# A change to a kernel

A Trainium2 kernel in Tile. Each change is traced through the code before it is run; then its result is given, and at the end why.

## The inputs

From the reference program:

~~~python
kernel_name = 'mk_gnn_ffn_d1_gnn_r8_6b59af'
~~~

The reference program's inputs, by name, type and shape:

~~~text
x: float32 [1250, 512]
src: int32 [20000]
dst: int32 [20000]
L0_gnn_Wq: float32 [512, 2048]
L0_gnn_bq: float32 [2048]
L0_gnn_Wk: float32 [512, 2048]
L0_gnn_bk: float32 [2048]
L0_gnn_Wv: float32 [512, 2048]
L0_gnn_bv: float32 [2048]
L0_gnn_Wskip: float32 [512, 2048]
L0_gnn_bskip: float32 [2048]
L0_gnn_Wlin: float32 [2048, 512]
L0_gnn_blin: float32 [512]
L0_gnn_gamma: float32 [512]
L0_gnn_beta: float32 [512]
L0_ffn_and_w1: float32 [160, 160]
L0_ffn_and_b1: float32 [160]
L0_ffn_and_w2: float32 [160, 160]
L0_ffn_and_b2: float32 [160]
L0_ffn_or_w1: float32 [160, 160]
L0_ffn_or_b1: float32 [160]
L0_ffn_or_w2: float32 [160, 160]
L0_ffn_or_b2: float32 [160]
L0_ffn_xor_w1: float32 [160, 160]
L0_ffn_xor_b1: float32 [160]
L0_ffn_xor_w2: float32 [160, 160]
L0_ffn_xor_b2: float32 [160]
~~~

## The kernel

This version passes the check below. Parts that the changes do not touch are left out, as marked.

~~~python
from contextlib import ExitStack
import concourse.bass as bass
import concourse.tile as tile
from concourse import mybir
from concourse._compat import with_exitstack
F = mybir.dt.float32
R = mybir.dt.float32r
H = mybir.dt.float16
B = mybir.dt.bfloat16
I = mybir.dt.int32
AF = mybir.ActivationFunctionType
OP = mybir.AluOpType
AX = mybir.AxisListType
N, D, NH, HC, E = 1250, 512, 4, 2048, 20000
KC = D // 128
TN = 125
NT = N // TN
GD = 8
EW = 128
NB = E // EW
NC, CN, CG = 4, 313, 44
NG = NC * CG
NQ = NG // 4
NS = NG * GD
NU = NS // 128
PAIRS = [(0,)] + [(t, t + 1) for t in range(1, NU, 2)]
EPS = 1e-5
BIG = 1e30
ROUND = float(1.5 * 2 ** 23)
def rows(ap, offset, pattern):
    return bass.AP(tensor=ap.tensor, offset=ap.offset + offset, ap=pattern)
@with_exitstack
def graph_ffn(ctx, tc, x, src, dst, WqT, WkT, WvT, WskT, Wlin, bias4, blin,
              gamma, beta, w1e, w2c, b2c, out):
    nc = tc.nc
    pe, act, dve, pool, sp = nc.tensor, nc.scalar, nc.vector, nc.gpsimd, nc.sync
    const = ctx.enter_context(tc.tile_pool(name="const", bufs=1))
    dram = ctx.enter_context(tc.tile_pool(name="dram", bufs=1, space=bass.MemoryType.DRAM))
    PS = bass.MemoryType.PSUM
    def copy_act(o, i, **k):
        act.activation(o, i, AF.Identity, **k)
    def mm3(o, lh, ll, rh, rl, first, last):
        pe.matmul(o, lh, rh, start=first, stop=False)
        pe.matmul(o, lh, rl, start=False, stop=False)
        pe.matmul(o, ll, rh, start=False, stop=last)
    table = dram.tile([N, 2 * D], H, name="table")
    dstp = dram.tile([NB + 2, EW], I, name="dstp")
    srcp = dram.tile([NB + 2, EW], I, name="srcp")
    pd = dram.tile([10, 128], F, name="pd")
    bnd = dram.tile([2, 256], F, name="bnd")
    reld = dram.tile([2, 128, EW], H, name="reld")
    idxT = const.tile([128, 256], I, name="idxT")
    jp = idxT[:, :128]
    pool.iota(jp, pattern=[[1, 128]], base=0, channel_multiplier=-1)
    identf = const.tile([128, 128], F, name="identf")
    dve.tensor_scalar(identf, jp, 0.0, None, op0=OP.is_equal)
    identh = const.tile([128, 128], H, name="identh")
    dve.tensor_scalar(identh, jp, 0.0, None, op0=OP.is_equal)
    pid = const.tile([128, 1], I, name="pid")
    pool.iota(pid, pattern=[[1, 1]], base=0, channel_multiplier=1)
    t8 = const.tile([128, 2], I, name="t8")
    dve.tensor_scalar(t8[:, 0:1], pid, 2, 7, op0=OP.logical_shift_right, op1=OP.bitwise_and)
    dve.tensor_scalar(t8[:, 1:2], pid, 3, None, op0=OP.bitwise_and)
    drow = const.tile([128, 1], F, name="drow")
    dve.tensor_copy(drow, t8[:, 0:1])
    hcol = const.tile([128, 1], F, name="hcol")
    dve.tensor_copy(hcol, t8[:, 1:2])
    h4 = const.tile([128, NH], F, name="h4")
    pool.iota(h4, pattern=[[1, NH]], base=0, channel_multiplier=0, allow_small_or_imprecise_dtypes=True)
    hmask = const.tile([128, NH], F, name="hmask")
    dve.tensor_scalar(hmask, h4, hcol, None, op0=OP.is_equal)
    s32 = const.tile([128, 4], I, name="s32")
    dve.tensor_scalar(s32[:, 0:1], pid, 31, None, op0=OP.bitwise_and)
    dve.tensor_scalar(s32[:, 1:2], pid, 5, None, op0=OP.logical_shift_right)
    s32f = const.tile([128, 2], F, name="s32f")
    dve.tensor_copy(s32f, s32[:, :2])
    selq = const.tile([128, 128], F, name="selq")
    pool.iota(selq, pattern=[[1, 32], [0, NH]], base=0, channel_multiplier=0, allow_small_or_imprecise_dtypes=True)
    dve.tensor_scalar(selq, selq, s32f[:, 0:1], None, op0=OP.is_equal)
    blk = const.tile([128, 4], F, name="blk")
    dve.tensor_scalar(blk, h4, s32f[:, 1:2], None, op0=OP.is_equal)
    zer = const.tile([128, 16], F, name="zer")
    dve.memset(zer, 0.0)
    g8 = const.tile([128, 2], F, name="g8")
    pool.iota(g8, pattern=[[128 * GD, 2]], base=0, channel_multiplier=GD, allow_small_or_imprecise_dtypes=True)
    d8 = const.tile([128, GD], F, name="d8")
    pool.iota(d8, pattern=[[1, GD]], base=0, channel_multiplier=0, allow_small_or_imprecise_dtypes=True)
    nthr = const.tile([128, 10], F, name="nthr")
    pool.iota(nthr, pattern=[[128, 10]], base=0, channel_multiplier=1, allow_small_or_imprecise_dtypes=True)
    w16 = const.tile([128, 4, 16], F, name="w16")
    pool.iota(w16, pattern=[[0, 4], [1, 16]], base=-16, channel_multiplier=0, allow_small_or_imprecise_dtypes=True)
    i16 = const.tile([128, 16], F, name="i16")
    pool.iota(i16, pattern=[[1, 16]], base=0, channel_multiplier=0, allow_small_or_imprecise_dtypes=True)
    gam = const.tile([128, D], F, name="gam")
    bet = const.tile([128, D], F, name="bet")
    w2b = const.tile([128, 480], F, name="w2b")
    b2b = const.tile([128, 2, 3], F, name="b2b")
    w18 = const.tile([18, 480], R, name="w18")
    bvW = const.tile([128, D], F, name="bvW")
    c0b = const.tile([128, D], F, name="c0b")
    slot = const.tile([128, 3, 16], F, name="slot")
    sloti = const.tile([128, 2, 16], I, name="sloti")
    seen = const.tile([1, 1], I, name="seen")
    sbT = const.tile([128, 4, NU], F, name="sbT")
    nrm = const.tile([128, NH, 2, 3], F, name="nrm")
    nrv = const.tile([128, 3, NH, 2], F, name="nrv")
    scA = const.tile([128, 2, NH], F, name="scA")
    scM = const.tile([128, 2, NH + 1], F, name="scM")
    scB = const.tile([128, 4, NH], F, name="scB")
    scR = const.tile([128, 3], F, name="scR")
    scO = const.tile([128, 2], F, name="scO")
    scZ = const.tile([128, NH], F, name="scZ")
    ubs = const.tile([128, KC, NH], F, name="ubs")
    bqk = const.tile([128, NH], F, name="bqk")
    XN = {c: const.tile([128, 2 * KC, 256], H, name=f"xn{c}") for c in range(2)}
    XV = {}
    m16 = ctx.enter_context(tc.tile_pool(name="m16", bufs=1, side="right"))
    mhi = m16.tile([128, KC, NH + 1, D], H, name="mhi")
    mlo = m16.tile([128, KC, NH + 1, D], H, name="mlo")
    a16p = ctx.enter_context(ExitStack())
    a16 = a16p.enter_context(tc.tile_pool(name="a16", bufs=1, side="right"))
    ahi = a16.tile([128, KC, NH, D], H, name="ahi")
    alo = a16.tile([128, KC, NH, D], H, name="alo")
    wb16 = a16.tile([128, KC, 2, NH], H, name="wb16")
    psp = ctx.enter_context(ExitStack())
    ps = psp.enter_context(tc.tile_pool(name="ps", bufs=1, space=PS))
    stg = ctx.enter_context(ExitStack())
    st = stg.enter_context(tc.tile_pool(name="st", bufs=4, side="left"))
    s1p = stg.enter_context(ExitStack())
    s1 = s1p.enter_context(tc.tile_pool(name="s1", bufs=1, side="left"))
    ones = st.tile([128, 128], F, name="ones", bufs=1)
    dve.memset(ones, 1.0)
    def bank(k, shape, dt=F):
        return ps.tile(shape, dt, name=f"b{k}" if k < 7 else "misc")
    squares = []
    def load_pair(w, r0, side, sq, bias=(), diag=None):
        raw = st.tile([128, 2, D], F, name="raw", bufs=3)
        sp.dma_start(raw, w[r0:r0 + 256, :].rearrange("(t p) d -> p t d", p=128))
        if diag is not None:
            for t in range(2):
                v = raw[:, t, (diag + t) * 128:(diag + t + 1) * 128]
                dve.tensor_add(v, v, identf)
        hi = st.tile([128, 2, D], R, name=side + "hi")
        lo = st.tile([128, 2, D], R, name=side + "lo")
        copy_act(hi, raw)
        (pool if w in (WskT,Wlin) else dve).tensor_sub(lo, raw, hi.bitcast(F))
        squares.append((raw, sq))
        for b in bias:
            bias_sum(b[0], raw, *b[1:])
        return hi, lo
    def square():
        while squares:
            raw, sq = squares.pop(0)
            jk = st.tile([128, 2 * D], B, name="jk", bufs=1)
            act.activation(jk, raw.rearrange("p t d -> p (t d)"), AF.Square, accum_out=sq)
    bqs = st.tile([128, NH, KC, 16], R, name="bqs", bufs=1)
    bks = st.tile([128, NH, KC, 16], R, name="bks", bufs=1)
    blr = st.tile([1, D], F, name="blr", bufs=1)
    pool.dma_start(blr, blin)
    brow = s1.tile([64, 128], F, name="pk")
    pool.dma_start(brow, bias4)
    last = s1.tile([1, NB], I, name="last")
    pool.dma_start(last, rows(dst, EW - 1, [[E, 1], [EW, NB]]))
    NPAD = (NB + 2) * EW - E
    pool.dma_start(dstp.rearrange("(o a) b -> o (a b)", o=1)[:, :E], dst.rearrange("(o a) -> o a", o=1))
    pool.dma_start(srcp.rearrange("(o a) b -> o (a b)", o=1)[:, :E], src.rearrange("(o a) -> o a", o=1))
    padi = s1.tile([1, 2, 2 * EW], I, name="cur")
    pool.memset(padi[:, 0], 2000)
    pool.memset(padi[:, 1], 0)
    for k, e in enumerate((dstp, srcp)):
        pool.dma_start(e.rearrange("(o a) b -> o (a b)", o=1)[:, E:], padi[:, k, :NPAD])
    pcol = bank(7, [128, 64])
    pe.transpose(pcol, brow, identf[:64, :64])
    colf = s1.tile([128, 4, NH, KC], F, name="colf")
    dve.tensor_copy(colf.rearrange("p a b c -> p (a b c)"), pcol)
    zb = s1.tile([128, NH * KC * 16], F, name="oth")
    dve.memset(zb, 0.0)
    for v, tl in ((0, bqs), (1, bks)):
        dve.tensor_copy(tl.rearrange("p a b c -> p (a b c)"), zb)
        for h in range(NH):
            r = 8 * v + 2 * h
            dve.tensor_copy(tl[:, h, :, r], colf[:, v, h, :])
            dve.tensor_sub(tl[:, h, :, r + 1], colf[:, v, h, :], tl.bitcast(F)[:, h, :, r])
    def bias_sum(acc, raw, v, h, c):
        for t in range(2):
            b = colf[:, v, h, c + t:c + t + 1]
            if h == c == t == 0:
                dve.tensor_scalar(acc, raw[:, t], b, None, op0=OP.mult)
            else:
                dve.scalar_tensor_tensor(acc, raw[:, t], b, acc, op0=OP.mult, op1=OP.add)
    bsq = s1.tile([128, 3, NH, KC], F, name="bsq")
    dve.tensor_mul(bsq[:, :2], colf[:, :2], colf[:, :2])
# ... lines 193 to 196 left out
    bqc = s1.tile([128, NH], F, name="bqc")
    dve.tensor_reduce(bqc, bsq[:, 2], axis=AX.X, op=OP.add)
    def bound(dst, k, a, b):
        t = s1.tile([128, 4], F, name="bnd", bufs=2)
        ti = t.bitcast(I)
        dve.tensor_mul(t[:, 0:1], a, b)
        dve.tensor_scalar(t[:, 0:1], t[:, 0:1], 1e-30, 1e30, op0=OP.max, op1=OP.min)
        dve.tensor_scalar(ti[:, 1:2], ti[:, 0:1], 23, None, op0=OP.logical_shift_right)
        dve.tensor_scalar(ti[:, 1:2], ti[:, 1:2], 129.0, None, op0=OP.add)
        di = dst.bitcast(I)
        dve.tensor_scalar(di[:, 1, k:k + 1], ti[:, 1:2], 1, 23, op0=OP.logical_shift_right,
                          op1=OP.logical_shift_left)
        dve.tensor_scalar(di[:, 0, k:k + 1], di[:, 1, k:k + 1], -1.0, float((254 + 15) << 23), op0=OP.mult,
                          op1=OP.add)
    def sums(src_, n, k=7):
        p = bank(k, [128, n])
        pe.matmul(p, ones, src_, start=True, stop=True)
        return p
    def newton(v, y, a):
        dve.tensor_scalar(y.bitcast(I), v.bitcast(I), 1, None, op0=OP.logical_shift_right)
        dve.tensor_scalar(y.bitcast(I), y.bitcast(I), -1.0, float(0x5F3759DF), op0=OP.mult, op1=OP.add)
        c = 1.0
        for _ in range(3):
            if v.shape[-1] == 1:
                dve.scalar_tensor_tensor(a, y, v, y, op0=OP.mult, op1=OP.mult)
            else:
                dve.tensor_mul(a, y, y)
                dve.tensor_mul(a, a, v)
            dve.scalar_tensor_tensor(y, a, 3.0 * c * c, y, op0=OP.subtract, op1=OP.mult)
            c *= -2.0 * c * c
        return 1.0 / c
    def norm_in():
        XS = {}
        def load(b):
            if b < NT // 2:
                XS[b] = s1.tile([TN, 2, D], F, name="xs", bufs=2)
                pool.dma_start(XS[b], x[2 * b * TN:2 * (b + 1) * TN, :].rearrange("(t p) d -> p t d", p=TN))
# ... lines 234 to 236 left out
        for b in range(NT // 2):
            mv = s1.tile([TN, 2, 2], F, name="mv", bufs=2)
            nr = s1.tile([TN, 3, 2], F, name="nr", bufs=2)
            xs = XS.pop(b)
            for k in range(2):
                bs = s1.tile([TN, 6], F, name="bs", bufs=2)
# ... lines 243 to 250 left out
            pk = s1.tile([TN, 2, 2, D], H, name="pk")
# ... lines 252 to 258 left out
    def plan():
        g16 = s1.tile([128, 128], F, name="g16")
        pool.iota(g16, pattern=[[1, 16], [0, GD]], base=0, channel_multiplier=0, allow_small_or_imprecise_dtypes=True)
        gq = s1.tile([128, 3], I, name="gq")
        dve.tensor_scalar(gq[:, 0:1], pid, 15, None, op0=OP.bitwise_and)
        dve.tensor_scalar(gq[:, 1:2], pid, 4, None, op0=OP.logical_shift_right)
        dve.tensor_scalar(gq[:, 2:3], pid, 7, None, op0=OP.bitwise_and)
        gf = s1.tile([128, 3], F, name="gf")
        dve.tensor_copy(gf, gq)
        dve.tensor_scalar(g16, g16, gf[:, 0:1], None, op0=OP.is_equal)
        gm = s1.tile([128, 8], F, name="gm")
        dve.tensor_scalar(gm, d8, gf[:, 1:2], None, op0=OP.is_equal)
        ck = s1.tile([NC * GD, 8], F, name="ck")
        cki = s1.tile([NC * GD, 2], I, name="cki")
        dve.tensor_scalar(cki[:, 0:1], pid[:NC * GD, :], 3, None, op0=OP.logical_shift_right)
        dve.tensor_scalar(cki[:, 1:2], pid[:NC * GD, :], 7, None, op0=OP.bitwise_and)
        dve.tensor_copy(ck[:, 0:2], cki)
        dve.tensor_scalar(ck[:, 2:3], ck[:, 0:1], float(-CN), float(N), op0=OP.mult, op1=OP.add)
        dve.tensor_scalar(ck[:, 2:3], ck[:, 2:3], float(CN), -1.0, op0=OP.min, op1=OP.add)
        dve.tensor_sub(ck[:, 2:3], ck[:, 2:3], ck[:, 1:2])
        dve.tensor_scalar(ck[:, 4:8], h4[:NC * GD, :], ck[:, 0:1], None, op0=OP.is_equal)
        cn = s1.tile([NC, 1], F, name="cn")
        dve.tensor_scalar(cn, pid[:NC, :], float(CN), None, op0=OP.mult)
        dm = s1.tile([128, GD], F, name="dm")
        dve.tensor_scalar(dm, d8, gf[:, 2:3], None, op0=OP.is_equal)
        lastf = s1.tile([1, NB], F, name="junk")
        dve.tensor_copy(lastf, last)
        pb = bank(6, [128, NB])
        pe.matmul(pb, ones[:1, :], lastf, start=True, stop=True)
        lb = s1.tile([128, NB], H, name="lb")
        copy_act(lb, pb)
        junk = s1.tile([128, NB], F, name="junk")
        yield
        def count(o, e, thr):
            w = e.shape[-1]
            dve.scalar_tensor_tensor(junk[:, :w], e, thr, one_w[:, :w], op0=OP.is_lt, op1=OP.mult, accum_out=o)
        one_w = s1.tile([128, NB], B, name="one_w")
        dve.memset(one_w, 1.0)
        pc = s1.tile([128, 2, 10], F, name="pc")
# ... lines 298 to 301 left out
        pi = s1.tile([128, 10], I, name="pi")
        dve.tensor_copy(pi, pc[:, 0])
        pw = s1.tile([128, 10, EW], I, name="wi")
        for t in range(10):
            pool.indirect_dma_start(out=pw[:, t, :], out_offset=None, in_=dstp,
                                    in_offset=bass.IndirectOffsetOnAxis(ap=pi[:, t:t + 1], axis=0))
        for _ in range(4):
            yield
        for t in range(10):
            count(pc[:, 1, t:t + 1], pw[:, t, :], nthr[:, t:t + 1])
            if t % 5 == 4:
                yield
        dve.scalar_tensor_tensor(pc[:, 1], pc[:, 0], float(EW), pc[:, 1], op0=OP.mult, op1=OP.add)
        sp.dma_start(pd.rearrange("t p -> p t"), pc[:, 1])
        w = CN + 1
        pn = s1.tile([NC * GD, 5, w], F, name="wi")
        io, nx = pn[:NC, 2], pn[:NC, 3]
        pool.dma_start(pn[:, 0, :], rows(pd, 0, [[CN, NC], [0, GD], [1, w]]))
        pool.dma_start(pn[:, 1, :], rows(pd, 1, [[CN, NC], [1, GD], [1, w]]))
        pool.iota(pn[:, 2, :], pattern=[[1, w]], base=0, channel_multiplier=0, allow_small_or_imprecise_dtypes=True)
        pool.tensor_scalar(pn[:, 4, :], pn[:, 2, :], ck[:, 2:3], 1e6, op0=OP.is_gt, op1=OP.mult)
        for _ in range(3):
            yield
        dve.tensor_add(pn[:, 1, :], pn[:, 1, :], pn[:, 4, :])
        dve.scalar_tensor_tensor(pn[:, 4, :], pn[:, 1, :], float(EW), pn[:, 0, :], op0=OP.subtract, op1=OP.is_le)
        pt = bank(6, [NC, w])
        pe.matmul(pt, ck[:, 4:8], pn[:, 4, :], start=True, stop=True)
        dve.tensor_add(nx, pt, io)
        yield
        for k in range(2):
            pool.dma_start(bnd[k].rearrange("(a b) -> a b", b=16), zer[:16, :16])
        cu = s1.tile([NC, CG + 1], F, name="cu")
        dve.memset(cu[:, 0:1], 0.0)
        for k in range(CG):
            a, b = min(k, CN), min(GD * k, CN) + 1
            dve.scalar_tensor_tensor(pn[:NC, 4, a:b], io[:, a:b], cu[:, k:k + 1], nx[:, a:b], op0=OP.is_equal,
                                     op1=OP.mult, accum_out=cu[:, k + 1:k + 2])
            if k % 4 == 3:
                yield
        bn = s1.tile([NC, 2, CG], F, name="bn")
        dve.tensor_sub(bn[:, 1, :], cu[:, 1:], cu[:, :CG])
        dve.tensor_scalar(bn[:, 0, :], cu[:, :CG], cn, None, op0=OP.add)
        for k in range(2):
            sp.dma_start(bnd[k, :NG].rearrange("(c s) -> c s", s=CG), bn[:, k, :])
        bc = s1.tile([128, 2, 2], F, name="bc")
        sp.dma_start(bc, rows(bnd, 0, [[1, 128], [256, 2], [128, 2]]))
        for _ in range(4):
            yield
        bi = s1.tile([128, 2], I, name="bi")
        dve.tensor_copy(bi, bc[:, 0, :])
        wp = s1.tile([128, 2], F, name="wp")
# ... lines 353 to 355 left out
        for _ in range(4):
            yield
        ci = s1.tile([128, 2], I, name="ci")
        dve.tensor_copy(ci, wp)
        wi = s1.tile([128, 2, 2, EW], I, name="wi")
# ... lines 361 to 364 left out
        for _ in range(4):
            yield
        rel = s1.tile([128, 2, EW], H, name="rel")
        for g in range(2):
            dve.tensor_scalar(rel[:, g, :], wi[:, g, 0, :], bc[:, 0, g:g + 1], None, op0=OP.subtract)
        sp.dma_start(reld.rearrange("g p e -> p g e"), rel)
        ge = s1.tile([128, 2, EW], H, name="ge")
        dve.tensor_scalar(ge, rel, 0.0, None, op0=OP.is_ge)
        cs = s1.tile([128, 2], F, name="cs")
# ... lines 374 to 377 left out
        fl = s1.tile([128, 1], F, name="fl")
        dve.tensor_reduce(fl, pt, axis=AX.X, op=OP.add)
        dve.tensor_scalar(fl, fl, float(E), None, op0=OP.is_equal)
        yield
        dve.tensor_copy(seen, fl[:1, :])
        dve.tensor_sub(bc[:, 0, :], bc[:, 0, :], g8)
        dve.scalar_tensor_tensor(bc[:, 0, :], bc[:, 0, :], fl, g8, op0=OP.mult, op1=OP.add)
        dve.tensor_scalar(bc[:, 1, :], bc[:, 1, :], float(GD), fl, op0=OP.subtract, op1=OP.mult)
        dve.tensor_scalar(bc[:, 1, :], bc[:, 1, :], float(GD), None, op0=OP.add)
        v8 = s1.tile([128, GD], F, name="v8", bufs=2)
        sl = s1.tile([128, 2, 2, GD], F, name="sl")
        for g in range(2):
            dve.tensor_scalar(sl[:, g, 0], d8, bc[:, 0, g:g + 1], None, op0=OP.add)
            dve.tensor_scalar(sl[:, g, 1], sl[:, g, 0], float(N), None, op0=OP.is_lt)
            dve.scalar_tensor_tensor(v8, d8, bc[:, 1, g:g + 1], sl[:, g, 1], op0=OP.is_lt, op1=OP.mult)
            dve.tensor_mul(sl[:, g, 0], sl[:, g, 0], v8)
# ... lines 394 to 396 left out
        def to_slots(v, n, k0):
            mv = s1.tile([128, 2, n, 8, GD], F, name=f"mv{n}")
            for g in range(2):
                dve.tensor_tensor(mv[:, g], v[:, g, :, None, :].to_broadcast([128, n, 8, GD]),
                                  gm[:, None, :, None].to_broadcast([128, n, 8, GD]), op=OP.mult)
            p = bank(6, [128, 2, n, 8, GD])
            for g in range(2):
                pe.matmul(p[:, g].rearrange("p k t d -> p (k t d)"), g16, mv[:, g].rearrange("p k t d -> p (k t d)"),
                          start=True, stop=True)
            for g in range(2):
                dve.tensor_tensor(mv[:, g], p[:, g], dm[:, None, None, :].to_broadcast([128, n, 8, GD]), op=OP.mult)
                dve.tensor_reduce(slot[:, k0:k0 + n, 8 * g:8 * g + 8], mv[:, g], axis=AX.X, op=OP.add)
# ... lines 409 to 411 left out
        srch = s1.tile([128, 2, EW], H, name="srch")
        copy_act(srch, wi[:, :, 1, :])
        pt = bank(6, [128, 2, 128], H)
        for g in range(2):
            pe.transpose(pt[:, g, :], srch[:, g, :], identh)
        copy_act(idxT, pt.rearrange("p a b -> p (a b)"))
        yield
        ct = s1.tile([128, 2, 1, GD], F, name="ct")
        for g in range(2):
            for d in range(GD):
                dve.scalar_tensor_tensor(junk[:, :EW], rel[:, g, :], float(d), one_w[:, :EW], op0=OP.is_equal,
                                         op1=OP.mult, accum_out=ct[:, g, 0, d:d + 1])
            yield
# ... lines 425 to 427 left out
    def ffn_weights():
        w1r = s1.tile([18, 480], F, name="pk")
# ... lines 430 to 440 left out
        hi = s1.tile([18, 480], R, name="xs", bufs=2)
        dve.tensor_copy(hi, w1r)
        lo = s1.tile([18, 480], F, name="xs", bufs=2)
        dve.tensor_sub(lo, w1r, hi.bitcast(F))
        pm = s1.tile([18, 3], F, name="pm")
# ... lines 446 to 454 left out
    def scales_a(pub):
        rw = st.tile([16, D], F, name="raw", bufs=3)
        copy_act(rw, pub)
        pt = bank(7, [128, KC, 16])
        for i in range(KC):
            pe.transpose(pt[:, i, :], rw[:, i * 128:(i + 1) * 128], identf[:16, :16])
        b = s1.tile([128, 2, KC, NH], F, name="bcol")
        for k in range(2):
            dve.tensor_reduce(b[:, k], pt[:, :, 8 * k:8 * k + 8].rearrange("p i (h l) -> p i h l", l=2), axis=AX.X, op=OP.add)
        for k, c in enumerate((2.0 ** -5, 2.0 ** -3, 8.0)):
            dve.tensor_scalar(scB[:, k], scA[:, 0], c, None, op0=OP.mult)
        dve.tensor_scalar(scB[:, 3], scA[:, 1], 2.0 ** -18 / float(D) ** 0.5, None, op0=OP.mult)
        def each(k):
            return scB[:, None, k].to_broadcast([128, KC, NH])
        dve.tensor_mul(ubs, b[:, 0], each(0))
        dve.tensor_mul(b[:, 1], b[:, 1], each(1))
        dve.tensor_copy(wb16[:, :, 0, :], b[:, 1])
        dve.tensor_sub(wb16[:, :, 1, :], b[:, 1], wb16[:, :, 0, :])
        t = s1.tile([128, NH], F, name="hm")
# ... lines 474 to 478 left out
    def chain(*gs):
        for g in gs:
            yield from g
    plan_work = chain(plan())
    norm_work = chain(norm_in(), ffn_weights())
    def advance(g, n=1):
        for _ in range(n):
            next(g, None)
    def evac(hi, lo, p, s):
        copy_act(hi, p, scale=s)
        dve.scalar_tensor_tensor(lo, p, s, hi, op0=OP.mult, op1=OP.subtract)
    LP, MV, MW, MS = {}, {}, {}, {}
    def load_a(u):
        h, c2 = divmod(u, 2)
        r0 = h * D + c2 * 256
        LP[u] = (load_pair(WqT, r0, "L", nrm[:, h, 0, c2:c2 + 1]), load_pair(WkT, r0, "R", nrm[:, h, 1, c2:c2 + 1]))
    def load_first():
        raw = [st.tile([128, 2, D], F, name="raw", bufs=3) for _ in range(2)]
        pr = [[st.tile([128, 2, D], R, name=side + k) for k in ("hi", "lo")] for side in "LR"]
        for t in range(2):
            for r, (hi, lo), w in zip(raw, pr, (WqT, WkT)):
                sp.dma_start(r[:, t], w[128 * t:128 * t + 128, :])
                copy_act(hi[:, t], r[:, t])
                dve.tensor_sub(lo[:, t], r[:, t], hi[:, t].bitcast(F))
        for k in range(2):
            squares.append((raw[k], nrm[:, 0, k, 0:1]))
        LP[0] = pr
    def load_v(h, c2):
        r0 = h * D + c2 * 256
        MV[h, c2] = load_pair(WvT, r0, "L", nrv[:, 0, h, c2:c2 + 1])
        MW[h, c2] = load_pair(Wlin, r0, "R", nrv[:, 1, h, c2:c2 + 1],
                              [(bvW, 2, h, 2 * c2), (c0b, 3, h, 2 * c2)], 2 * c2 if h == 0 else None)
    def load_s(h, c2):
        MS[h, c2] = load_pair(WskT, h * D + c2 * 256, "L", nrv[:, 2, h, c2:c2 + 1])
    load_first()
    load_a(1)
    square()
    pub = bank(5, [16, D])
    nb = 0
    for h in range(NH):
        pa = [bank((nb + i) % 5, [128, D]) for i in range(KC)]
        nb += KC
        for c2 in range(2):
            u = 2 * h + c2
            if u + 2 < 2 * NH:
                load_a(u + 2)
            else:
                load_v(0, u + 2 - 2 * NH)
            if u >= 2 * NH - 2:
                square()
            (qh, ql), (kh, kl) = LP.pop(u)
            for c in range(2):
                cc = 2 * c2 + c
                f, e = (h == 0 and cc == 0), (h == NH - 1 and cc == KC - 1)
                if cc == KC - 1:
                  with tc.high_priority(offset=150):
                    p = sums(nrm[:, h].rearrange("p a b -> p (a b)"), 6)
                    n2 = s1.tile([128, 2], F, name="n2", bufs=2)
                    dve.tensor_reduce(n2, p.rearrange("p (a b) -> p a b", b=3), axis=AX.X, op=OP.add)
                    bound(scA, h, n2[:, 0:1], n2[:, 1:2])
                for i in range(KC):
                    s = slice(i * 128, (i + 1) * 128)
                    mm3(pa[i], qh[:, c, s], ql[:, c, s], kh[:, c], kl[:, c], cc == 0, cc == KC - 1)
                pe.matmul(pub, bqs[:, h, cc, :], kh[:, c], start=f, stop=False)
                pe.matmul(pub, bqs[:, h, cc, :], kl[:, c], start=False, stop=False)
                pe.matmul(pub, bks[:, h, cc, :], qh[:, c], start=False, stop=False)
                pe.matmul(pub, bks[:, h, cc, :], ql[:, c], start=False, stop=e)
                if cc == KC - 1:
                  with tc.high_priority(offset=150):
                    for i in range(KC):
                        evac(ahi[:, i, h, :], alo[:, i, h, :], pa[i], scA[:, 0, h:h + 1])
                if c == 1:
                    square()
                advance(norm_work)
                advance(plan_work, 4)
    advance(norm_work)
    scales_a(pub)
    psk = [bank(2 + i, [128, D]) for i in range(KC)]
    nb = 0
    for h in range(NH):
        pairs = [MV.pop((h, k)) for k in range(2)], [MW.pop((h, k)) for k in range(2)]
        V = [(a[:, c], b[:, c]) for a, b in pairs[0] for c in range(2)]
        W = [(a[:, c], b[:, c]) for a, b in pairs[1] for c in range(2)]
        for i in range(KC):
            if i % 2 == 0:
                load_s(h, i // 2)
            if i == 3:
                square()
            s = slice(i * 128, (i + 1) * 128)
            if i == 0:
              with tc.high_priority(offset=150):
                pn = bank(nb % 2, [128, 2, 2])
                nb += 1
                for k in range(2):
                    pe.matmul(pn[:, k], ones, nrv[:, k, h, :], start=True, stop=True)
                n2 = s1.tile([128, 2], F, name="n2", bufs=2)
                dve.tensor_reduce(n2, pn, axis=AX.X, op=OP.add)
                bound(scM, h, n2[:, 0:1], n2[:, 1:2])
            p = bank(nb % 2, [128, D])
            nb += 1
            for c in range(KC):
                mm3(p, V[c][0][:, s], V[c][1][:, s], W[c][0], W[c][1], c == 0, c == KC - 1)
            with tc.high_priority(offset=150):
                evac(mhi[:, i, h, :], mlo[:, i, h, :], p, scM[:, 0, h:h + 1])
            advance(norm_work)
            advance(plan_work, 4)
        for c2 in range(2):
            if h + 1 < NH:
# ... lines 587 to 589 left out
            for c in range(2):
                cc = 2 * c2 + c
                f, e = (h == 0 and cc == 0), (h == NH - 1 and cc == KC - 1)
                for i in range(KC):
                    s = slice(i * 128, (i + 1) * 128)
                    mm3(psk[i], sh[:, c, s], sl[:, c, s], W[cc][0], W[cc][1], f, e)
                advance(plan_work, 4)
    advance(norm_work, 1000)
    advance(plan_work, 1000)
    pn = bank(nb % 2, [128, 2, 2 * NH])
    nb += 1
    for k in range(2):
        pe.matmul(pn[:, k], ones, nrv[:, 1 + k].rearrange("p h b -> p (h b)"), start=True, stop=True)
    n2 = s1.tile([128, 2], F, name="n2", bufs=2)
    dve.tensor_reduce(n2, pn, axis=AX.X, op=OP.add)
    bound(scM, NH, n2[:, 0:1], n2[:, 1:2])
    bm = s1.tile([128, 4], F, name="bm")
    dve.tensor_reduce(bm[:, 0:1], scM[:, 1], axis=AX.X, op=OP.max)
    dve.tensor_reduce(bm[:, 1:2], scM[:, 0], axis=AX.X, op=OP.min)
    dve.tensor_copy(scO[:, 0:1], bm[:, 1:2])
    dve.tensor_scalar(scO[:, 1:2], bm[:, 0:1], 2.0 ** -23, None, op0=OP.mult)
    zz = s1.tile([128, NH], F, name="hm")
# ... lines 612 to 617 left out
    def load_xn(T, xg):
        pool.indirect_dma_start(out=xg, out_offset=None, in_=table,
                                in_offset=bass.IndirectOffsetOnAxis(ap=sloti[:, 0, T:T + 1], axis=0))
        sp.dma_start_transpose(XV[T], xg)
    def views(c):
        for k, T in enumerate(PAIRS[c]):
            XV[T] = XN[c][:, :, 128 * k:128 * k + 128]
    for c in range(2):
        xg = st.tile([128, 2, 2 * D], H, name="raw", bufs=3)
# ... lines 627 to 629 left out
    for i in range(KC):
        evac(mhi[:, i, NH, :], mlo[:, i, NH, :], psk[i], scO[:, 0:1])
    pool.tensor_add(c0b[:1], c0b[:1], blr)
    for k, o in enumerate((bvW, c0b)):
        p = bank(6 + k, [128, D])
        pe.matmul(p, ones, o, start=True, stop=True)
        copy_act(o, p)
    stg.close()
    gp = ExitStack()
    gs = gp.enter_context(tc.tile_pool(name="gs", bufs=2, side="left"))
    UT, X, XT, SP_, MK, PP, RDN, PT, ZS, ZT, FP = ({} for _ in range(11))
    def qbk(nt, xv):
        p = bank(7, [128, 2, 8])
        for k in range(nt):
            n = slice(128 * k, 128 * k + 128)
            for i in range(KC):
                pe.matmul(p[:, k, :NH], xv[:, KC + i, n], wb16[:, i, 0, :], start=(i == 0), stop=False,
                          skip_group_check=True)
            for i in range(KC):
                pe.matmul(p[:, k, :], xv[:, i, n], wb16[:, i].rearrange("p a b -> p (a b)"),
                          start=False, stop=(i == KC - 1), skip_group_check=True)
        sb = gs.tile([128, 2, 2, NH], F, name="sb", bufs=1)
        copy_act(sb[:, :nt].rearrange("p k a h -> p k (a h)"), p[:, :nt], scale=0.25)
        dve.tensor_add(sb[:, :nt, 0], sb[:, :nt, 0], sb[:, :nt, 1])
        dve.tensor_add(sb[:, :nt, 0], sb[:, :nt, 0], bqk[:, None, :].to_broadcast([128, nt, NH]))
        return sb[:, :nt, 0]
    def u_block(j, h, nt, xv, ut, nb):
        nn = 128 * nt
        p = bank(nb % 2, [128, 256])
        js = slice(j * 128, (j + 1) * 128)
        for i in range(KC):
            mm3(p[:, :nn], ahi[:, i, h, js], alo[:, i, h, js], xv[:, i, :nn], xv[:, KC + i, :nn], i == 0, i == KC - 1)
        tm = gs.tile([128, 256], F, name="tm")
        tv, pv = (a[:, :nn].rearrange("p (t n) -> p t n", n=128) for a in (tm, p))
        kw = dict(scale=2.0 ** -13, bias=ubs[:, j, h:h + 1])
        copy_act(tv, pv, **kw)
        copy_act(ut[:, :nt, j, 0, :, h], pv, **kw)
        dve.tensor_sub(ut[:, :nt, j, 1, :, h], tv, ut[:, :nt, j, 0, :, h])
    def u_work(c):
        t0, nt = PAIRS[c][0], len(PAIRS[c])
        ut = gs.tile([128, 2, KC, 2, 128, NH], H, name="ut")
        for k in range(nt):
            UT[t0 + k] = ut[:, k]
        xv = XN[c]
        for j in range(KC):
            for h in range(NH):
                u_block(j, h, nt, xv, ut, j * NH + h)
                if (j, h) == (1, 0):
                    sb1 = qbk(nt, xv)
                    sbk = gs.tile([128, 4, 2, NH], F, name="sbk", bufs=1)
                    for k in range(nt):
                        dve.tensor_tensor(sbk[:, :, k], sb1[:, None, k].to_broadcast([128, 4, NH]),
                                          blk[:, :, None].to_broadcast([128, 4, NH]), op=OP.mult)
                    p = bank(7, [128, 4, 2, NH])
                    for k in range(nt):
                        pe.matmul(p[:, :, k], selq, sbk[:, :, k], start=True, stop=True)
                    for k in range(nt):
                        dve.tensor_mul(sbk[:, :, k], p[:, :, k], hmask[:, None, :].to_broadcast([128, 4, NH]))
                    dve.tensor_reduce(sbT[:, :, t0:t0 + nt], sbk[:, :, :nt], axis=AX.X, op=OP.add)
                yield
    def gather(q):
        for k in range(4):
            g = 4 * q + k
            X[g] = gs.tile([128, 2 * D], H, name="xe", bufs=12)
            pool.indirect_dma_start(out=X[g], out_offset=None, in_=table,
                                    in_offset=bass.IndirectOffsetOnAxis(ap=idxT[:, g:g + 1], axis=0))
    def xpose(q):
        for k in range(4):
            g = 4 * q + k
            XT[g] = gs.tile([128, 2 * KC, 128], H, name="xt", bufs=8)
            sp.dma_start_transpose(XT[g], X[g])
    def masks(q):
        mk = gs.tile([128, 4, EW], B, name="mk")
        mr = mk.bitcast(H)
        for k in range(4):
            sp.dma_start(mr[:, k, :], rows(reld, 4 * (q + k) * EW, [[EW, 4], [0, 32], [1, EW]]))
        dve.tensor_scalar(mk, mr, drow, -BIG, op0=OP.not_equal, op1=OP.mult)
        for k in range(4):
            MK[q + k] = mk[:, k, :]
    def scores(q):
        p = bank(2 + q % 2, [128, 3, EW])
        SP_[q] = p
        xv = [XT[4 * q + k].rearrange("p (l c) e -> p c l e", l=2) for k in range(4)]
        t, ql = divmod(q, 4)
        def u(k, j, l):
            return UT[t][:, j, l, 32 * ql + GD * k:32 * ql + GD * k + GD, :].rearrange("p n h -> p (n h)")
        def both(j, stop):
            for k in range(4):
                pe.matmul(p[32 * k:32 * k + 32, :2, :], u(k, j, 0), xv[k][:, j], start=(j == 0), stop=stop,
                          skip_group_check=True)
        def high(j):
            for k in range(4):
                pe.matmul(p[32 * k:32 * k + 32, 0, :], u(k, j, 1), xv[k][:, j, 0, :], start=False,
                          stop=False, skip_group_check=True)
        for j in range(KC):
            if j < KC - 1:
                both(j, False)
                high(j)
            else:
                high(j)
                both(j, True)
    def softmax(q):
        p = SP_[q]
        t1 = gs.tile([128, EW], F, name="t1", bufs=1)
        dve.scalar_tensor_tensor(t1, p[:, 0, :], sbT[:, q % 4, q // 4:q // 4 + 1], MK.pop(q), op0=OP.add, op1=OP.add)
        c = gs.tile([128, 4], F, name="c4", bufs=4)
# ... lines 736 to 738 left out
        PP[q] = gs.tile([128, EW], F, name="pp")
# ... lines 740 to 743 left out
    def ptrans(q):
        p = SP_.pop(q)[:, 2, :]
        pe.transpose(p, PP.pop(q), identf)
        th = gs.tile([128, 128], H, name="th")
        tl = gs.tile([128, 128], H, name="tl")
        copy_act(th, p, scale=4096.0)
        dve.scalar_tensor_tensor(tl, p, 4096.0, th, op0=OP.mult, op1=OP.subtract)
        PT[q] = (th, tl)
    def zsum(q):
        th, tl = PT.pop(q)
        p = bank(4, [128, D])
        xv = [X.pop(4 * q + k) for k in range(4)]
        for s, (w, l) in enumerate(((th, 0), (th, 1), (tl, 0))):
            for k in range(4):
                pe.matmul(p[32 * k:32 * k + 32], w[:, 32 * k:32 * k + 32], xv[k][:, D * l:D * l + D],
                          start=(s == 0), stop=(s == 2), skip_group_check=True)
        ZS[q] = gs.tile([128, D], F, name="zs")
        copy_act(ZS[q], p, scale=RDN.pop(q))
    def ztrans(q):
        p = bank(5, [128, KC, 128])
        zs = ZS.pop(q)
        for i in range(KC):
            pe.transpose(p[:, i, :], zs[:, i * 128:(i + 1) * 128], identf)
        t, ql = divmod(q, 4)
        if ql == 0:
            ZT[t] = (gs.tile([128, KC, 4, 128], H, name="zh"), gs.tile([128, KC, 4, 128], H, name="zl"))
        zh, zl = ZT[t]
        copy_act(zh[:, :, ql, :], p)
        dve.tensor_sub(zl[:, :, ql, :], p, zh[:, :, ql, :])
    def tail_mm(t):
        p = bank(0 if t == NU - 1 else 6, [128, D])
        wide = None
        if t in (NU - 2, NU - 1):
            if t == NU - 2:
                FP["end"] = gs.tile([128, 2, 3, D], F, name="ut")
# ... lines 779 to 782 left out
        for h in (NH, *range(NH)):
            for i in range(KC):
                if h < NH:
                    lh, ll = zh[:, i, :, h], zl[:, i, :, h]
                else:
                    lh, ll = XV[t][:, i], XV[t][:, KC + i]
                mm3(p, lh, ll, mhi[:, i, h, :], mlo[:, i, h, :], k == 0, k == 5 * KC - 1)
                k += 1
                yield
        rests.append(tail_rest(t, p, wide))
    def norm_col(hx):
        bs = gs.tile([128, 6], F, name="bs2")
        mv = gs.tile([128, 4], F, name="mv2")
        dve.bn_stats(bs, hx)
        dve.bn_aggr(mv[:, :2], bs)
        dve.tensor_scalar(mv[:, 1:2], mv[:, 1:2], EPS, None, op0=OP.add)
        return mv[:, 0:1], mv[:, 2:3], newton(mv[:, 1:2], mv[:, 2:3], mv[:, 3:4])
    def first_part(t, wide):
        if wide is None:
            xt, ha, xd = (gs.tile([128, D], F, name=n, bufs=1) for n in ("xin", "ha", "xd"))
        else:
            xt, ha, xd = (wide[:, k, :] for k in range(3))
        pool.indirect_dma_start(out=xt, out_offset=None, in_=x,
                                in_offset=bass.IndirectOffsetOnAxis(ap=sloti[:, 0, t:t + 1], axis=0))
        dve.scalar_tensor_tensor(ha, bvW, slot[:, 2, t:t + 1], c0b, op0=OP.mult, op1=OP.add)
        pool.tensor_add(xt, xt, bet)
        FP[t] = xt, ha, xd
    def tail_rest(t, p, wide):
# ... lines 811 to 815 left out
        mu, rs, _ = norm_col(ha)
# ... lines 817 to 825 left out
        bt = gs.tile([128, 4, 16], F, name="bt", bufs=1)
        dve.scalar_tensor_tensor(bt, xd[:, 16:80].rearrange("p (a b) -> p a b", b=16), 0.5, w16, op0=OP.is_gt,
                                 op1=OP.mult)
        fi = gs.tile([128, 4, 4], F, name="fi")
        dve.tensor_reduce(fi[:, 0, :], bt, axis=AX.X, op=OP.min)
        dve.tensor_scalar(fi[:, 1, :], fi[:, 0, :], 0.0, 16.0, op0=OP.is_lt, op1=OP.mult)
        in6 = gs.tile([128, 2, 6], F, name="in6")
# ... lines 833 to 837 left out
        inp = gs.tile([128, 2, 3, 6], R, name="inp")
# ... lines 839 to 845 left out
        inT = gs.tile([18, 2, 128], R, name="inT", bufs=1)
        copy_act(inT, pi)
        yield
        y = gs.tile([128, 2, 3], F, name="y")
        scr = gs.tile([128, 160], F, name="scr", bufs=1)
# ... lines 851 to 858 left out
        w = gs.tile([128, 8], F, name="w8")
# ... lines 860 to 867 left out
        rs_ = gs.tile([128, 2], F, name="res")
# ... lines 869 to 872 left out
        oh = gs.tile([128, 2, 16], F, name="oh")
# ... lines 874 to 881 left out
    def step(q):
        while q:
            try:
                next(q[0])
                return
            except StopIteration:
                q.pop(0)
    def fill(k, r=0):
        for _ in range(k):
            step(tails)
        for _ in range(r):
            step(rests)
    XN[2] = gs.tile([128, 2 * KC, 256], H, name="xn2", bufs=1)
    def load_pair_xn(c):
        if c > 2:
            XN[c] = XN[c - 3]
        views(c)
        for T in PAIRS[c]:
            load_xn(T, gs.tile([128, 2 * D], H, name="xe", bufs=12))
# ... lines 901 to 945 left out
    with tc.If(found == 0):
        with ExitStack() as fb:
            gs = fb.enter_context(tc.tile_pool(name="fs", bufs=1, side="left"))
            CW = (NB + 2) * EW // 128
            ei = gs.tile([128, 2, CW], I, name="ei")
            for k, e in enumerate((dstp, srcp)):
                sp.dma_start(ei[:, k, :], e.rearrange("a b -> (a b)").rearrange("(p c) -> p c", p=128))
            ef = gs.tile([128, 2, CW], F, name="ef")
            dve.tensor_copy(ef, ei)
            io = gs.tile([128, 1280], F, name="io")
            pool.iota(io, pattern=[[1, 1280]], base=0, channel_multiplier=0, allow_small_or_imprecise_dtypes=True)
            xa = gs.tile([TN, NT, 2 * D], H, name="xa")
# ... lines 958 to 960 left out
            xf = gs.tile([128, 2 * KC, 1280], H, name="xf")
            for t in range(10):
                xg = gs.tile([128, 2 * D], H, name="xg")
# ... lines 964 to 966 left out
            for t in range((N + 127) // 128):
                XV[t] = xf[:, :, t * 128:(t + 1) * 128]
                sbn = qbk(1, xf[:, :, t * 128:(t + 1) * 128])
                ut = gs.tile([128, 1, KC, 2, 128, NH], H, name="ut")
# ... lines 971 to 975 left out
                for c in range(CW):
                    os = gs.tile([128, N], B, name="os", bufs=2)
                    dve.tensor_scalar(os, io[:, :N], ef[:, 1, c:c + 1], None, op0=OP.is_equal)
                    od = gs.tile([128, 128], B, name="od", bufs=2)
# ... lines 980 to 982 left out
                cn = gs.tile([128, N], F, name="cn")
                for k, (a, w) in enumerate(cols):
                    copy_act(cn[:, a:a + w], pn[k][:, :w])
                mk = gs.tile([128, N], F, name="mk")
# ... lines 987 to 989 left out
                zh = gs.tile([128, KC, 4, 128], H, name="zh")
                zl = gs.tile([128, KC, 4, 128], H, name="zl")
                ZT[t] = (zh, zl)
                for h in range(NH):
                    s_ = gs.tile([128, N], F, name="s_")
# ... lines 995 to 1001 left out
                    c = gs.tile([128, 4], F, name="c4")
# ... lines 1003 to 1012 left out
                    for k in range(NT):
                        p = bank(7, [TN, 128])
                        pe.transpose(p, s_[:, k * TN:(k + 1) * TN], identf)
                        th = gs.tile([TN, 128], H, name="th", bufs=2)
                        tl = gs.tile([TN, 128], H, name="tl", bufs=2)
# ... lines 1018 to 1020 left out
                    zs = gs.tile([128, D], F, name="zs")
# ... lines 1022 to 1031 left out
_OUTS = [((N, D), 'float32')]
def kernel(**inputs):
# ... lines 1034 to 1054 left out
    for name, a in feeds.items():
        a = _np.ascontiguousarray(a)
        arrays[f"in_{name}_dram"] = a
        args.append(nc.dram_tensor(f"in_{name}_dram", a.shape, _mybir.dt.from_np(a.dtype), kind="ExternalInput").ap())
    for i, (shape, dtype) in enumerate(_OUTS):
        args.append(nc.dram_tensor(f"out_{i}_dram", shape, _mybir.dt.from_np(_np.dtype(dtype)), kind="ExternalOutput").ap())
# ... lines 1061 to 1065 left out
~~~

## The check

Each version is built for the chip and then run in the instruction-level simulator with its race detector on. The run must end, and the outputs must be finite and agree with the reference within bounds. A version can fail by a data race, a semaphore race, a deadlock, NaN or inf, wrong values, a read of memory that it has not written, or a refusal by the build. The simulator fills memory that was never written with NaN and refuses most reads of bytes that still belong to an earlier tile. Tile gives a tile its slot at its first write; tiles of one tag take their slots in the order in which the code first writes them, while other ready work may be reordered; a deadlock over slots is found when the kernel is built.

## Change 1, to the kernel above

~~~diff
--- before.py
+++ after.py
@@ -49,6 +49,16 @@
     pd = dram.tile([10, 128], F, name="pd")
     bnd = dram.tile([2, 256], F, name="bnd")
     reld = dram.tile([2, 128, EW], H, name="reld")
+    psp = ctx.enter_context(ExitStack())
+    ps = psp.enter_context(tc.tile_pool(name="ps", bufs=1, space=PS))
+    m16 = ctx.enter_context(tc.tile_pool(name="m16", bufs=1, side="right"))
+    mhi = m16.tile([128, KC, NH + 1, D], H, name="mhi")
+    mlo = m16.tile([128, KC, NH + 1, D], H, name="mlo")
+    warm = mlo[:, 0, 0, :]
+    dve.memset(warm, 0.0)
+    pw = ps.tile([128, D], F, name="b6")
+    for k in range(8):
+        pe.matmul(pw, warm[:, :128], warm, start=True, stop=True)
     idxT = const.tile([128, 256], I, name="idxT")
     jp = idxT[:, :128]
     pool.iota(jp, pattern=[[1, 128]], base=0, channel_multiplier=-1)
@@ -114,16 +124,11 @@
     bqk = const.tile([128, NH], F, name="bqk")
     XN = {c: const.tile([128, 2 * KC, 256], H, name=f"xn{c}") for c in range(2)}
     XV = {}
-    m16 = ctx.enter_context(tc.tile_pool(name="m16", bufs=1, side="right"))
-    mhi = m16.tile([128, KC, NH + 1, D], H, name="mhi")
-    mlo = m16.tile([128, KC, NH + 1, D], H, name="mlo")
     a16p = ctx.enter_context(ExitStack())
     a16 = a16p.enter_context(tc.tile_pool(name="a16", bufs=1, side="right"))
     ahi = a16.tile([128, KC, NH, D], H, name="ahi")
     alo = a16.tile([128, KC, NH, D], H, name="alo")
     wb16 = a16.tile([128, KC, 2, NH], H, name="wb16")
-    psp = ctx.enter_context(ExitStack())
-    ps = psp.enter_context(tc.tile_pool(name="ps", bufs=1, space=PS))
     stg = ctx.enter_context(ExitStack())
     st = stg.enter_context(tc.tile_pool(name="st", bufs=4, side="left"))
     s1p = stg.enter_context(ExitStack())
@@ -133,8 +138,15 @@
     def bank(k, shape, dt=F):
         return ps.tile(shape, dt, name=f"b{k}" if k < 7 else "misc")
     squares = []
+    nraw = [0]
+    def raw_tile():
+        nraw[0] += 1
+        k = nraw[0] % 5
+        if k < 2:
+            return XN[k].bitcast(F).rearrange("p a (b c) -> p (a b) c", c=128).rearrange("p (t k) c -> p t (k c)", t=2)
+        return st.tile([128, 2, D], F, name="raw", bufs=3)
     def load_pair(w, r0, side, sq, bias=(), diag=None):
-        raw = st.tile([128, 2, D], F, name="raw", bufs=3)
+        raw = raw_tile()
         sp.dma_start(raw, w[r0:r0 + 256, :].rearrange("(t p) d -> p t d", p=128))
         if diag is not None:
             for t in range(2):
@@ -213,8 +225,7 @@
         pe.matmul(p, ones, src_, start=True, stop=True)
         return p
     def newton(v, y, a):
-        dve.tensor_scalar(y.bitcast(I), v.bitcast(I), 1, None, op0=OP.logical_shift_right)
-        dve.tensor_scalar(y.bitcast(I), y.bitcast(I), -1.0, float(0x5F3759DF), op0=OP.mult, op1=OP.add)
+        dve.tensor_scalar(y.bitcast(I), v.bitcast(I), -0.5, float(0x5F3759DF), op0=OP.mult, op1=OP.add)
         c = 1.0
         for _ in range(3):
             if v.shape[-1] == 1:
@@ -493,7 +504,7 @@
         r0 = h * D + c2 * 256
         LP[u] = (load_pair(WqT, r0, "L", nrm[:, h, 0, c2:c2 + 1]), load_pair(WkT, r0, "R", nrm[:, h, 1, c2:c2 + 1]))
     def load_first():
-        raw = [st.tile([128, 2, D], F, name="raw", bufs=3) for _ in range(2)]
+        raw = [raw_tile() for _ in range(2)]
         pr = [[st.tile([128, 2, D], R, name=side + k) for k in ("hi", "lo")] for side in "LR"]
         for t in range(2):
             for r, (hi, lo), w in zip(raw, pr, (WqT, WkT)):
@@ -513,10 +524,10 @@
     load_first()
     load_a(1)
     square()
-    pub = bank(5, [16, D])
+    pub = bank(7, [16, D])
     nb = 0
     for h in range(NH):
-        pa = [bank((nb + i) % 5, [128, D]) for i in range(KC)]
+        pa = [bank((nb + i) % 6, [128, D]) for i in range(KC)]
         nb += KC
         for c2 in range(2):
             u = 2 * h + c2
@@ -697,7 +708,13 @@
         for k in range(4):
             g = 4 * q + k
             XT[g] = gs.tile([128, 2 * KC, 128], H, name="xt", bufs=8)
-            sp.dma_start_transpose(XT[g], X[g])
+            if q >= 40 and k == 3:
+                p = bank(g % 2, [128, 2 * KC, 128], H)
+                for i in range(2 * KC):
+                    pe.transpose(p[:, i], X[g][:, 128 * i:128 * i + 128], identh)
+                dve.tensor_copy(XT[g], p)
+            else:
+                sp.dma_start_transpose(XT[g], X[g])
     def masks(q):
         mk = gs.tile([128, 4, EW], B, name="mk")
         mr = mk.bitcast(H)
~~~

### Trace

**Step 1. The diff in order.**
- Pools `ps` and `m16` open earlier. `warm = mlo[:, 0, 0, :]` is zeroed on DVE and eight matmuls write `pw`, tag `b6`.
- The old openings of `m16` and `ps` go away.
- `raw_tile()` sends two of every five raw loads into the const tiles `XN[0]` and `XN[1]`, viewed as fp32. `load_pair` and `load_first` use it.
- `newton` drops its shift instruction and uses one multiply-add on the integer view.
- `pub` moves from tag `b5` to `misc`. `pa` rotates over six banks, `b0` to `b5`.
- `xpose` with `q >= 40`, `k == 3` uses eight PE transposes into bank `g % 2` and a DVE copy into `XT[g]`.

**Step 2. Warm-up.** Who writes `warm` before the matmuls read it? `dve.memset(warm, 0.0)` does, and Tile tracks that read after write. Operands are fp16: stationary `[128,128]`, moving `[128,512]`. The output is `[128,512]` fp32, 2048 bytes, which is exactly one bank as the Trainium skill's PSUM page requires. Every matmul has `start=True`, so nothing accumulates. `pw` has no reader and is released after its last matmul; the next `b6` tile takes the slot then. Later `evac(mhi..., mlo[:, 0, 0, :])` writes the same bytes of the same tile, after the warm reads by tracked order. The local `pw` in `plan` is a different name in a different scope.

**Step 3. Pool order.** On the right side, `m16` still opens before `a16`, so the stack there is unchanged. `ps` is PSUM and is not stacked with SBUF tiles. No SBUF size grows.

**Step 4. The XN view.** `XN[k]` is `[128, 8, 256]` fp16, 4096 bytes per partition. `.bitcast(F)` gives `[128, 8, 128]`. With `c=128`, `b` is 1, so `(a b)` is 8; `t=2` leaves `k=4`, and the result is `[128, 2, 512]` contiguous fp32. That equals the shape `[128, 2, D]` of the pool tile, and `raw.rearrange("p t d -> p (t d)")` still merges. Starts are 4-byte aligned. The readers are ACT, DVE and Pool on SBUF, all legal.

**Step 5. Are deferred squares safe on a static buffer?** With a pool tile, a late square merely holds the slot. With `XN`, a square emitted after the next load of the same buffer would read the new data, so emission order matters.
- Call numbers: `load_first` takes 1 (XN1) and 2 (pool); `load_a(1)` takes 3, 4; `square()` flushes all four.
- u=0: `load_a(2)` takes 5 (XN0) and 6 (XN1). Buffer XN1 was last used by call 1, already squared. `if c == 1: square()` flushes 5 and 6.
- u=2 takes 9 and 10 (XN0); call 5 is long squared. u=5 takes 15 and 16.
- u=6, 7 take 17 to 20 through `load_v`, with `square()` right after.
- Phase B, h=0: `load_s` takes 21 (XN1) and 22, flushed at `i == 3`.

Reuse distance is five calls, and at most four loads are pending in the printed code so far.

**Step 6. The remaining phase-B loads.** The lines under `if h + 1 < NH:` are left out, so whether a `square()` stands there cannot be read. Assuming `load_v` there and no flush, the pending set runs to six. For h=1 it is 23 to 28, holding 25 and 26, not reused before 30. The next is 29 to 34, holding 30 and 31, not reused before 35. The last is 35 to 40, where 40 lands on XN0 before 35 is squared. Only in that last group could a raw load be overwritten before its square, and only without a flush on an unseen line. It would also touch only an operand norm inside a power-of-two bound. The printed lines show no fault.

**Step 7. XN's real use.** `views(c)` and `load_xn` write `XN` through `sp.dma_start_transpose(XV[T], xg)`, after all `load_pair` calls in the code. The earlier copies, subtractions, bias sums and squares are accesses of the same tile, so the write waits for them. In the columns that `qbk` and `u_block` read, the scratch data is replaced before they read.

**Step 8. Newton.** Before: `magic - (bits >> 1)` through fp32. Now: `bits * -0.5 + magic`. With v = 1, bits are 1065353216; half is 532676608, and the magic 1597463007 minus it is 1064786399, up to fp32 rounding of about 128 units. Dropping the floor changes at most half a unit. Three Newton steps absorb it. The removed instruction only wrote `y`, which the new one writes in full.

**Step 9. `pub` in `misc`.** Its accumulation runs from u=0 to u=7 with one `start`, and `copy_act(rw, pub)` in `scales_a` ends its life. Could another `misc` tile be demanded meanwhile so that `pub` cannot finish? `pcol` comes before. In the loop `sums(..., 6)` names bank 6 explicitly, and every printed `bank` call in `plan` uses 6. `pt = bank(7, [128, KC, 16])` follows the copy that frees `pub`, and its transposes need only `rw`.

One suspicion remains: the `pt` reduced into `fl` is made on left-out lines. If it used the default 7, it would wait for `pub`. A later `b6` tile of `plan` would then hold back `sums(..., 6)`, hence `scA`, `evac`, `pa` and perhaps `pub` itself, which would be a cycle. Nothing printed shows that. `ffn_weights` is partly left out too; a `misc` tile there would merely be delayed, since its tags `xs` and `pk` do not feed the loop.

**Step 10. `pa` over six.** h=0: banks 0,1,2,3; h=1: 4,5,0,1; h=2: 2,3,4,5; h=3: 0,1,2,3. Each is freed by `evac`. `psk` takes 2 to 5 and the phase-B `p` takes 0 and 1, all after those evacuations by tag order. `pub` no longer collides with bank 5.

**Step 11. PE transposes.** NQ is 44, so q is 40 to 43 and g is 163, 167, 171, 175, all odd: bank 1. `[128, 8, 128]` fp16 is 2048 bytes, one bank. Output dtype equals input dtype, fp16 with `identh`, and 2-byte pairs are even and aligned, where the PSUM page says each element lands in its place. Block i gives `XT[p, i, e] = X[e, 128i + p]`, the layout `scores` reads with `(l c)`. The DVE copy reads PSUM and writes SBUF, both legal.

Bank 1 is shared with `u_block`. The last pair (9,10) must be complete before `scores(36)`, and `xt` with eight buffers keeps `xpose(40)` waiting only on `scores(38)`, which needs no later bank-1 tile. `tail_mm(10)` takes bank 0.

**Step 12. Forecast.** No printed line gives a certain fault. The riskiest new access is the reuse of `XN` as raw storage beneath deferred squares, closed in the printed phases by `if c == 1: square()` and by `if i == 3: square()`. Next is `pub` in `misc`, supported by the explicit bank 6 in `sums(nrm..., 6)` and in `plan`. The forecast is a pass, with the unseen bank choice as the main doubt.

Verdict before the run: it passes the check (chance of passing: 71 in 100).

### Result

The version deadlocked.

~~~text
DeadlockException: Deadlock detected!
Tile misc_447 (needed by I-448, InstMatmult from kernel.py::225) is waiting for a slot of tag 'misc' (without tag= or offset=, a tile's tag is its name) of pool 'ps' (bufs=1); all of that tag's slots are held by misc_246.
Tile b0_513 (needed by I-532, InstMatmult from kernel.py::43) is waiting for a slot of tag 'b0' (without tag= or offset=, a tile's tag is its name) of pool 'ps' (bufs=1); all of that tag's slots are held by b0_247.
Tile b1_514 (needed by I-535, InstMatmult from kernel.py::43) is waiting for a slot of tag 'b1' (without tag= or offset=, a tile's tag is its name) of pool 'ps' (bufs=1); all of that tag's slots are held by b1_248.
Tile Lhi_719 (needed by I-721, InstActivation from kernel.py::41) is waiting for a slot of tag 'Lhi' (without tag= or offset=, a tile's tag is its name) of pool 'st' (bufs=4); all of that tag's slots are held by Lhi_252, Lhi_394, Lhi_517, Lhi_619.
Tile b2_713 (needed by I-729, InstMatmult from kernel.py::43) is waiting for a slot of tag 'b2' (without tag= or offset=, a tile's tag is its name) of pool 'ps' (bufs=1); all of that tag's slots are held by b2_249.
Tile b3_714 (needed by I-732, InstMatmult from kernel.py::43) is waiting for a slot of tag 'b3' (without tag= or offset=, a tile's tag is its name) of pool 'ps' (bufs=1); all of that tag's slots are held by b3_250.
Tile b4_715 (needed by I-735, InstMatmult from kernel.py::43) is waiting for a slot of tag 'b4' (without tag= or offset=, a tile's tag is its name) of pool 'ps' (bufs=1); all of that tag's slots are held by b4_511.
Tile b5_716 (needed by I-738, InstMatmult from kernel.py::43) is waiting for a slot of tag 'b5' (without tag= or offset=, a tile's tag is its name) of pool 'ps' (bufs=1); all of that tag's slots are held by b5_512.
[cut]
~~~

## Trying a fix

The first line sets the rest off: misc_447, needed by I-448 at line 225, waits for misc_246. Line 225 is the matmul in `sums(src_, n, k=7)`. In `sums(nrm[...], 6)` the 6 is the column count `n`, not the bank, so step 9 misread it: the tile is `misc`. `pub = bank(7, ...)`, set by the change, is misc_246 and lives until `scales_a`. For h=0 the order is: the sum gives `scA`, `scA` lets `evac` free b0_247 to b3_250, later heads need those banks, and only the last head ends `pub`. That is a cycle, closed through the Lhi and bank lines, and the message is cut. Sums need a short-lived tag. The default `k=6` also covers unseen calls that use it, and keeps six rotating banks.

~~~diff
--- before.py
+++ after.py
@@ -221,5 +221,5 @@
         dve.tensor_scalar(di[:, 0, k:k + 1], di[:, 1, k:k + 1], -1.0, float((254 + 15) << 23), op0=OP.mult,
                           op1=OP.add)
-    def sums(src_, n, k=7):
+    def sums(src_, n, k=6):
         p = bank(k, [128, n])
         pe.matmul(p, ones, src_, start=True, stop=True)
~~~

The norm sums now share b6 with `plan`, whose printed b6 tiles have readers that depend on none of the head loop's results, so `scA`, `evac` and finally `pub` can proceed. No PSUM tag is added. The main risk is an unseen `bank(7)` in `ffn_weights`: it would wait for `pub`, harmless unless a later b6 tile depends on it. A pass is likely. Chance of passing: 79 in 100.

The patched version passed the check.

The pass bears out that the head loop's `sums` call must not take `misc` while `pub` holds it; the patched version was not run on a chip. The patch cures the fault and keeps `pub` in `misc` and six rotating banks. In exchange, the head loop's sums now share the single slot of `b6` with the tiles of `plan`. That unseen calls use the default is a guess. Moving `pub` back to `b5` with `% 5` would also free `misc`.

## Why change 1 failed

The deciding rule, from the message, is that a tile waits while all slots of its tag are held. With one slot, an accumulator must not share a tag with a tile that is first written after it and that its own remaining uses depend on. `pcol` also takes `misc` and feeds `pub` through `bqs` and `bks`, but it comes before `pub` and is harmless. The original kernel kept `pub` in `b5`, and `% 5` kept `pa` out of that bank, so `pub` did not hold `misc` against the short sums of the first loop.

On a chip. The build stops while the instructions are being ordered, so no program exists and nothing reaches a chip.

The trace in hindsight. Step 9 went wrong. It asked the right question, whether another `misc` tile is demanded while `pub` lives, but assumed the position of an argument and never matched it to the printed `def sums(src_, n, k=7)`.

The same step wrote out almost the whole cycle but hung it on an unseen `pt` in `plan`, through `b6`. The printed call closes it directly at h=0. Step 12 repeats the misreading as support for the pass, and its "No printed line gives a certain fault" is false for that reason.

Step 10 goes wrong as a consequence: "Each is freed by `evac`" depends on `scA`, which never comes. Its bank rotation is counted correctly. The doubt in step 6 over raw loads in `XN` is not what failed; the patched version leaves that code alone and passed with it.

To carry over. When a long-lived accumulator moves to a one-slot PSUM tag, resolve every helper call in its lifetime against the helper's signature, defaults included, to see which tag it really takes. Then ask whether the accumulator's own end depends on one of those tiles.
